# A change to a kernel

A Trainium2 kernel in Tile for eight cores. Each change is traced through the code before it is run; then its result is given, and at the end why.

## The inputs

From the reference program:

~~~python
kernel_name = 'mk_prb_d1_jaxref_r8_6d6c79'
~~~

The reference program's inputs, by name, type and shape, before any split over the cores:

~~~text
L0_attn_x: bfloat16 [4, 1024, 128]
L0_attn_in_proj_w: bfloat16 [256, 128]
L0_attn_in_proj_b: bfloat16 [256]
L0_attn_conv_w: bfloat16 [128, 1, 4]
L0_attn_conv_b: bfloat16 [128]
L0_attn_x_proj_w: bfloat16 [96, 128]
L0_attn_x_proj_b: bfloat16 [96]
L0_attn_dt_proj_w: bfloat16 [128, 64]
L0_attn_dt_proj_b: bfloat16 [128]
L0_attn_A_log: bfloat16 [1, 16]
L0_attn_D_param: bfloat16 [128]
L0_attn_out_proj_w: bfloat16 [128, 128]
L0_attn_out_proj_b: bfloat16 [128]
L0_attn_skip_proj_w: bfloat16 [128, 128]
L0_attn_skip_proj_b: bfloat16 [128]
L0_ffn_rms_w: bfloat16 [128]
L0_ffn_gate_w: bfloat16 [8, 128]
L0_ffn_W1: bfloat16 [8, 128, 512]
L0_ffn_b1: bfloat16 [8, 512]
L0_ffn_W2: bfloat16 [8, 512, 128]
L0_ffn_b2: bfloat16 [8, 128]
~~~

## The kernel

This version passes the check below.

~~~python
import numpy as np
import ml_dtypes
import concourse.bass as bass
from concourse import mybir
from concourse.libnrt import CoreAddress, logical_to_physical_core_id, get_dma_mask_from_physical
F32 = mybir.dt.float32
BF = mybir.dt.bfloat16
F16 = mybir.dt.float16
U32 = mybir.dt.uint32
I32 = mybir.dt.int32
AF = mybir.ActivationFunctionType
ALU = mybir.AluOpType
AX = mybir.AxisListType
ENG = mybir.EngineType
def input_shard_spec():
    return {
        "L0_attn_x": (("core_a", "core_b"), None, None),
        "L0_attn_A_log": (None, "hbm"),
    }
def kernel(tc, ins, outs):
    nc = tc.nc
    V, S, G, T, Y = nc.vector, nc.scalar, nc.gpsimd, nc.tensor, nc.sync
    out = outs[0]
    x = ins["L0_attn_x"]
    NS = 8
    PAD = 3
    NB = 15
    KS = (slice(0, 4), slice(4, 7), slice(7, 8))
    TS = ((0, 512), (512, 384), (896, 128))
    idn = np.eye(128, dtype=np.float32)
    def table(name, a):
        return nc.inline_tensor(np.ascontiguousarray(a).astype(ml_dtypes.bfloat16), name=name)
    sel = np.zeros((128, 2, 16), np.float32)
    for jj in range(2):
        for n in range(8):
            sel[64 + 8 * jj + n, jj, n] = 1.0
            sel[80 + 8 * jj + n, jj, 8 + n] = 1.0
    cmn = np.zeros((128, 4), np.float32)
    for t in range(3):
        for k in range(3 - t):
            cmn[k, t] = 1.0
    half01 = np.zeros((128, 128), np.float32)
    half01[0:2, :] = 0.5
    rep = lambda v: np.tile(np.asarray(v, np.float32)[None, :], (128, 1))
    tabA = table("tabA", np.concatenate([idn, sel.reshape(128, 32), cmn], axis=1))
    tabB = table("tabB", np.concatenate([np.triu(np.ones((128, 128)), 1), np.ones((128, 128)), rep(8 - np.arange(8)), rep(64 * np.arange(8)), rep(np.arange(16)), 0.5 * idn, half01, idn, 0 * idn, idn], axis=1))
    with (
        tc.sbuf_pool(name="cst", bufs=1) as cst,
        tc.sbuf_pool(name="big", bufs=1) as big,
        tc.sbuf_pool(name="wk", bufs=2) as wk,
        tc.psum_pool(name="pm", bufs=2) as pm,
        tc.psum_pool(name="ph", bufs=4) as ph,
        tc.psum_pool(name="pacc", bufs=2) as pacc,
        tc.manual_schedule(),
    ):
        xa = big.tile([128, 8, 128], BF, name="xa")
        w_in = cst.tile([128, 2, 128], BF, name="w_in")
        tA = cst.tile([128, 164], BF, name="tA")
        cw = cst.tile([128, 4], BF, name="cw")
        vec = cst.tile([128, 6], BF, name="vec")
        wx = cst.tile([96, 129], BF, name="wx")
        w_dt = cst.tile([128, 64], BF, name="w_dt")
        alog = cst.tile([128, NS], BF, name="alog")
        gw = cst.tile([8, 128], BF, name="gw")
        rmsb = cst.tile([8, 128], BF, name="rmsb")
        tB = cst.tile([128, 928], BF, name="tB")
        w_os = cst.tile([128, 2, 128], BF, name="w_os")
        brow = cst.tile([128, 128], BF, name="brow")
        b1p = cst.tile([128, 512], BF, name="b1p")
        b2p = cst.tile([128, 128], BF, name="b2p")
        W1 = big.tile([128, 8, 512], BF, name="W1")
        W2 = big.tile([128, 8, 512], BF, name="W2")
        col = lambda a: a.rearrange("(p o) -> p o", o=1)
        row = lambda a: a.rearrange("(o p) -> o p", o=1)
        wz = cst.tile([128, 512], BF, name="wz")
        V.memset(wz[:], 0.0)
        V.memset(b1p[:], 0.0)
        V.memset(brow[:], 0.0)
        V.memset(b2p[:], 0.0)
        S.preload_act_table_set("exp_and_others")
        Y.dma_start(out=xa[:, 0:4, :], in_=x[0, 0:512, :].rearrange("(p k) d -> p k d", k=4))
        S.dma_start(out=w_in[:], in_=ins["L0_attn_in_proj_w"].rearrange("(a p) d -> p a d", p=128))
        S.dma_start(out=cw[:], in_=ins["L0_attn_conv_w"].rearrange("d a k -> d (a k)"))
        Y.dma_start(out=tA[:], in_=tabA[:, :])
        Y.dma_start(out=xa[:, 4:7, :], in_=x[0, 512:896, :].rearrange("(p k) d -> p k d", k=3))
        Y.dma_start(out=xa[:, 7:8, :], in_=x[0, 896:1024, :].rearrange("(p k) d -> p k d", k=1))
        S.dma_start(out=alog[:], in_=ins["L0_attn_A_log"].rearrange("a n -> (a n)").partition_broadcast(128))
        Y.dma_start(out=vec[:, 0:2], in_=ins["L0_attn_in_proj_b"].rearrange("(a p) -> p a", p=128))
        Y.dma_start(out=vec[:, 2:3], in_=col(ins["L0_attn_conv_b"]))
        Y.dma_start(out=w_dt[:], in_=ins["L0_attn_dt_proj_w"][:, :])
        Y.dma_start(out=wx[:, 0:128], in_=ins["L0_attn_x_proj_w"][:, :])
        Y.dma_start(out=wx[:, 128:129], in_=col(ins["L0_attn_x_proj_b"]))
        Y.dma_start(out=gw[:], in_=ins["L0_ffn_gate_w"][:, :])
        Y.dma_start(out=rmsb[:], in_=ins["L0_ffn_rms_w"][:].partition_broadcast(8))
        Y.dma_start(out=vec[:, 3:4], in_=col(ins["L0_attn_dt_proj_b"]))
        Y.dma_start(out=tB[:], in_=tabB[:, :])
        Y.dma_start(out=vec[:, 4:5], in_=col(ins["L0_attn_D_param"]))
        Y.dma_start(out=vec[:, 5:6], in_=col(ins["L0_ffn_rms_w"]))
        for h in range(2):
            Y.dma_start(out=W1[:, 4 * h:4 * h + 4, :], in_=ins["L0_ffn_W1"][4 * h:4 * h + 4, :, :].rearrange("e d f -> d e f"))
        Y.dma_start(out=b1p[0:8, :], in_=ins["L0_ffn_b1"][:, :])
        Y.dma_start(out=b2p[0:8, :], in_=ins["L0_ffn_b2"][:, :])
        Y.dma_start(out=w_os[:, 0, :], in_=ins["L0_attn_out_proj_w"][:, :])
        Y.dma_start(out=w_os[:, 1, :], in_=ins["L0_attn_skip_proj_w"][:, :])
        Y.dma_start(out=brow[0:1, :], in_=row(ins["L0_attn_out_proj_b"]))
        Y.dma_start(out=brow[1:2, :], in_=row(ins["L0_attn_skip_proj_b"]))
        jy = Y.partition_id()
        ident = tA[:, 0:128]
        selt = tA[0:96, 128:160].rearrange("p (j n) -> p j n", j=2)
        cm = tA[0:3, 160:163]
        ustr, onesm, rv, m64, i16 = tB[:, 0:128], tB[:, 128:256], tB[:, 256:264], tB[:, 264:272], tB[:, 272:288]
        ihalf, h01 = tB[:, 288:416], tB[:, 416:544]
        t3 = tB[:, 544:928].rearrange("p (a m) -> p a m", a=3)
        pwarm = pm.tile([128, 512], F32, name="pwarm", tag="m")
        def warm(n):
            for _ in range(n):
                T.matmul(out=pwarm[:], lhsT=wz[:, 0:128], rhs=wz[:], start=True, stop=True)
        warm(5)
        jt = T.partition_id() % 2
        jg = G.partition_id() % 2
        warm(2)
        xnT = big.tile([128, PAD + 1024], BF, name="xnT")
        G.memset(xnT[:, 0:PAD], 0.0)
        mhalf = cst.tile([128, 4], F32, name="mhalf")
        G.memset(mhalf[:], -0.5)
        io = cst.tile([128, 64 * NB], F16, name="io")
        G.iota(io[:], pattern=[[1, 64 * NB]], base=0, channel_multiplier=0, allow_small_or_imprecise_dtypes=True)
        pidx = cst.tile([128, 1], F32, name="pidx")
        G.iota(pidx[:], pattern=[[0, 1]], base=0, channel_multiplier=1, allow_small_or_imprecise_dtypes=True)
        mv = cst.tile([128, 8, 2], F32, name="mv")
        rs = cst.tile([128, 8], F32, name="rs")
        xn = big.tile([128, 8, 128], BF, name="xn")
        cwf = cst.tile([128, 4], F32, name="cwf")
        vecf = cst.tile([128, 6], F32, name="vecf")
        aneg = cst.tile([128, NS], F32, name="aneg")
        wk4 = cst.tile([128, 4, 128], BF, name="wk4")
        wT = cst.tile([128, 5, 128], BF, name="wT")
        xrT = big.tile([128, 4, 128], BF, name="xrT")
        xc = big.tile([128, 1024], BF, name="xc")
        sres = big.tile([128, 1024], BF, name="sres")
        dl = big.tile([128, 1024], F32, name="dl")
        u = big.tile([128, 1024], BF, name="u")
        a = big.tile([128, NS, 1024], F32, name="a")
        dbu = big.tile([128, NS, 1024], BF, name="dbu")
        hst = big.tile([128, NS, 1024], BF, name="hst")
        send = big.tile([128, 8, 128], BF, name="send")
        got = big.tile([128, 8, 1024], BF, name="got")
        bcd = nc.dram_tensor("bcd", [2, 16, 512], BF)
        bcs = big.tile([128, 16, 1024], BF, name="bcs")
        bcv = [cst.tile([16, 512], BF, name=f"bcv{h}") for h in range(2)]
        def stats(h):
            st = wk.tile([128, 4, 6], F32, name=f"st{h}", tag="st")
            for q in range(4):
                V.bn_stats(out=st[:, q, :], in_=xa[:, 4 * h + q, :])
            for q in range(4):
                V.bn_aggr(out=mv[:, 4 * h + q, :], in_=st[:, q, :])
            sl = slice(4 * h, 4 * h + 4)
            V.tensor_scalar(out=rs[:, sl], in0=mv[:, sl, 1], scalar1=1e-5, scalar2=None, op0=ALU.add)
            G.tensor_tensor(out=rs[:, sl], in0=rs[:, sl], in1=mhalf[:], op=ALU.pow)
        def normalize(h, e):
            for q in range(4):
                i = 4 * h + q
                e.tensor_scalar(out=xn[:, i, :], in0=xa[:, i, :], scalar1=mv[:, i, 0:1], scalar2=rs[:, i:i + 1], op0=ALU.subtract, op1=ALU.mult)
        def turn(h):
            pt = pm.tile([128, 4, 128], BF, name=f"pt{h}", tag="m")
            for q in range(4):
                T.transpose(out=pt[:, q, :], in_=xn[:, 4 * h + q, :], identity=ident)
            return pt
        def conv(h):
            b = PAD + 512 * h
            z = pm.tile([128, 512], F32, name=f"z{h}", tag="m")
            for k in range(4):
                T.matmul(out=z[:], lhsT=wT[:, k, :], rhs=xnT[:, b - 3 + k:b + 509 + k], start=(k == 0), stop=(k == 3 and h == 1))
            if h == 0:
                T.matmul(out=z[:, 0:3], lhsT=nbT[:], rhs=cm, start=False, stop=True)
            return z
        def silu(h, z):
            S.activation(out=xc[:, 512 * h:512 * h + 512], in_=z[:], func=AF.Silu, bias=bconv[:, 0:1])
        def presid(h):
            b = PAD + 512 * h
            prs = ph.tile([128, 512], F32, name=f"prs{h}", tag="hp")
            T.matmul(out=prs[:], lhsT=wT[:, 4, :], rhs=xnT[:, b:b + 512], start=True, stop=True)
            return prs
        def resid(h, prs):
            S.activation(out=sres[:, 512 * h:512 * h + 512], in_=prs[:], func=AF.Silu, bias=vecf[:, 1:2])
        def pdt(h):
            p = pm.tile([128, 512], F32, name=f"pdt{h}", tag="m")
            T.matmul(out=p[:], lhsT=wcT[:], rhs=xc[:, 512 * h:512 * h + 512], start=True, stop=True)
            return p
        def softplus(h, p):
            S.activation(out=dl[:, 512 * h:512 * h + 512], in_=p[:], func=AF.Softplus, bias=bdt[:, 0:1])
        def prows(h):
            pb = pacc.tile([16, 512], F32, name=f"pb{h}", tag="yp")
            T.matmul(out=pb[:], lhsT=wbT[:], rhs=xc[:, 512 * h:512 * h + 512], start=True, stop=True)
            return pb
        def spread_rows(h, order):
            Y.dma_start(out=bcd[h, :, :], in_=bcv[h][:])
            for n0, w in order:
                Y.dma_start(out=bcs[:, n0:n0 + w, 512 * h:512 * h + 512], in_=bcd[h, n0:n0 + w, :].partition_broadcast(128))
        def decay(n, c):
            t0, L = TS[c]
            sl = slice(t0, t0 + L)
            S.activation(out=a[:, n, sl], in_=dl[:, sl], func=AF.Exp, scale=aneg[:, n:n + 1])
        def pre(c, n0, n1, e):
            t0, L = TS[c]
            sl = slice(t0, t0 + L)
            ub = u[:, sl].unsqueeze(1).broadcast_to([128, n1 - n0, L])
            e.tensor_tensor(out=dbu[:, n0:n1, sl], in0=bcs[:, n0:n1, sl], in1=ub, op=ALU.mult)
        ptx = ph.tile([128, 5, 128], BF, name="ptx", tag="hp")
        for k in range(4):
            T.transpose(out=ptx[:, k, :], in_=xa[:, bass.ds(4 * jt + k, 1), :].rearrange("p o d -> p (o d)"), identity=ident)
        stats(0)
        V.tensor_copy(out=cwf[:], in_=cw[:])
        for k in range(4):
            S.activation(out=wk4[:, k, :], in_=w_in[:, 0, :], func=AF.Copy, scale=cwf[:, k:k + 1])
        S.activation(out=aneg[:], in_=alog[:], func=AF.Exp)
        pw = ph.tile([128, 6, 128], BF, name="pw", tag="hp")
        T.transpose(out=pw[:, 4, :], in_=w_in[:, 1, :], identity=ident)
        for k in range(4):
            T.transpose(out=pw[:, k, :], in_=wk4[:, k, :], identity=ident)
        stats(1)
        S.copy(out=wT[:], in_=pw[:, 0:5, :])
        gf = cst.tile([8, 128], F32, name="gf")
        gm = cst.tile([8, 1], F32, name="gm")
        ghl = cst.tile([8, 2, 128], BF, name="ghl")
        normalize(0, V)
        pt0 = turn(0)
        pq = ph.tile([128, 512], F32, name="pq", tag="hp")
        pqb = pacc.tile([128, 1024], BF, name="pqb", tag="yp")
        wbT = cst.tile([128, 16], BF, name="wbT")
        bbc = cst.tile([16, 1], F32, name="bbc")
        wdT = cst.tile([64, 128], BF, name="wdT")
        wcT = cst.tile([128, 128], BF, name="wcT")
        bdt = cst.tile([128, 1], F32, name="bdt")
        sj = selt[:, bass.ds(jt, 1), :].rearrange("p o n -> p (o n)")
        cs = cst.tile([128, 1], F32, name="cs")
        nbw = cst.tile([128, 3], BF, name="nbw")
        bconv = cst.tile([128, 1], F32, name="bconv")
        nbT = cst.tile([3, 128], BF, name="nbT")
        xo = xnT[:, PAD:PAD + 512].rearrange("d (p k) -> d k p", k=4)
        V.tensor_copy(out=vecf[:, 0:3], in_=vec[:, 0:3])
        V.tensor_scalar(out=nbw[:], in0=cwf[:, 0:3], scalar1=vecf[:, 0:1], scalar2=-1.0, op0=ALU.mult, op1=ALU.mult)
        T.transpose(out=pqb[0:3, 128:256], in_=nbw[:, :], identity=ident)
        T.transpose(out=pqb[0:64, 0:128], in_=w_dt[:, :], identity=ident)
        T.matmul(out=pq[:, 0:16], lhsT=wx[:, 0:128], rhs=sj, start=True, stop=True)
        T.matmul(out=pq[0:16, 16:17], lhsT=sj, rhs=wx[:, 128:129], start=True, stop=True)
        V.tensor_copy(out=xo[:, 0:2, :], in_=pt0[:, 0:2, :])
        S.copy(out=xo[:, 2:4, :], in_=pt0[:, 2:4, :])
        S.preload_act_table_set("silu_and_others")
        V.tensor_copy(out=wdT[:], in_=pqb[0:64, 0:128])
        V.tensor_copy(out=nbT[:], in_=pqb[0:3, 128:256])
        z0 = conv(0)
        pc = pm.tile([128, 512], F32, name="pc", tag="m")
        T.matmul(out=pc[:, 0:128], lhsT=wx[0:64, 0:128], rhs=wdT[:], start=True, stop=True)
        T.matmul(out=pc[:, 128:129], lhsT=wdT[:], rhs=wx[0:64, 128:129], start=True, stop=True)
        prs0 = presid(0)
        V.reduce_sum(out=cs[:], in_=cwf[:], axis=AX.X)
        V.tensor_copy(out=wbT[:], in_=pq[:, 0:16])
        V.scalar_tensor_tensor(out=bconv[:], in0=cs[:], scalar=vecf[:, 0:1], in1=vecf[:, 2:3], op0=ALU.mult, op1=ALU.add)
        V.tensor_copy(out=bbc[:], in_=pq[0:16, 16:17])
        V.tensor_tensor(out=gf[:], in0=gw[:], in1=rmsb[:], op=ALU.mult)
        V.tensor_copy(out=xrT[:], in_=ptx[:, 0:4, :])
        V.reduce_sum(out=gm[:], in_=gf[:], axis=AX.X)
        V.tensor_copy(out=vecf[:, 3:4], in_=vec[:, 3:4])
        V.scalar_tensor_tensor(out=gf[:], in0=gm[:].broadcast_to([8, 128]), scalar=-1.0 / 128, in1=gf[:], op0=ALU.mult, op1=ALU.add)
        silu(0, z0)
        V.tensor_copy(out=wcT[:], in_=pc[:, 0:128])
        V.tensor_copy(out=ghl[:, 0, :], in_=gf[:])
        V.tensor_tensor(out=bdt[:], in0=pc[:, 128:129], in1=vecf[:, 3:4], op=ALU.add)
        V.tensor_tensor(out=ghl[:, 1, :], in0=gf[:], in1=ghl[:, 0, :], op=ALU.subtract)
        resid(0, prs0)
        S.preload_act_table_set("softplus")
        pdt0 = pdt(0)
        for i in range(2):
            T.transpose(out=ptx[:, 4, 8 * i:8 * i + 8], in_=ghl[:, i, :], identity=ident[0:8, 0:8])
        gT = cst.tile([128, 16], BF, name="gT")
        V.tensor_copy(out=gT[:], in_=ptx[:, 4, 0:16])
        pb0 = prows(0)
        pg = pacc.tile([128, 4, 8], F32, name="pg", tag="yp")
        for k in range(4):
            for i in range(2):
                T.matmul(out=pg[:, k, :], lhsT=xrT[:, k, :], rhs=gT[:, 8 * i:8 * i + 8], start=(i == 0), stop=(i == 1))
        softplus(0, pdt0)
        S.preload_act_table_set("exp_and_others")
        V.tensor_scalar(out=bcv[0][:], in0=pb0[:], scalar1=bbc[:, 0:1], scalar2=None, op0=ALU.add)
        spread_rows(0, ((0, 2), (8, 2), (2, 2), (10, 2), (4, 4), (12, 4)))
        for h in range(2):
            Y.dma_start(out=W2[:, 4 * h:4 * h + 4, :], in_=ins["L0_ffn_W2"][4 * h:4 * h + 4, :, :].rearrange("e (p a) d -> p e (a d)", a=4))
        G.tensor_scalar(out=aneg[:], in0=aneg[:], scalar1=-1.0, scalar2=None, op0=ALU.mult)
        normalize(1, G)
        own = bass.ds(4 * jg, 4)
        ms = cst.tile([128, 4], F32, name="ms")
        G.tensor_tensor(out=ms[:], in0=rs[:, own], in1=rs[:, own], op=ALU.mult)
        G.tensor_tensor(out=ms[:], in0=ms[:], in1=mv[:, own, 1], op=ALU.mult)
        r2 = cst.tile([128, 4], F32, name="r2")
        G.tensor_scalar(out=r2[:], in0=ms[:], scalar1=1e-6, scalar2=None, op0=ALU.add)
        G.tensor_tensor(out=r2[:], in0=r2[:], in1=mhalf[:], op=ALU.pow)
        rf = cst.tile([128, 4], F32, name="rf")
        G.tensor_tensor(out=rf[:], in0=rs[:, own], in1=r2[:], op=ALU.mult)
        xnr = big.tile([128, 4, 128], BF, name="xnr")
        G.tensor_tensor(out=xnr[:], in0=xn[:, own, :], in1=r2[:].unsqueeze(2).broadcast_to([128, 4, 128]), op=ALU.mult)
        pt1 = turn(1)
        pwarm = ph.tile([128, 512], F32, name="pwarm2", tag="hp")
        for _ in range(4):
            T.matmul(out=pwarm[:], lhsT=wz[:, 0:128], rhs=wz[:], start=True, stop=True)
        V.tensor_copy(out=vecf[:, 4:6], in_=vec[:, 4:6])
        diagD = cst.tile([128, 128], BF, name="diagD")
        G.tensor_scalar(out=diagD[:], in0=ihalf, scalar1=vecf[:, 4:5], scalar2=None, op0=ALU.mult)
        lg = cst.tile([128, 4, 8], F32, name="lg")
        V.tensor_copy(out=lg[:], in_=pg[:])
        mx = cst.tile([128, 4], F32, name="mx")
        V.reduce_max(out=mx[:], in_=lg[:], axis=AX.X)
        b8 = lambda t: t[:].unsqueeze(2).broadcast_to([128, 4, 8])
        oh = cst.tile([128, 4, 8], F32, name="oh")
        rvb = rv.unsqueeze(1).broadcast_to([128, 4, 8])
        V.tensor_tensor(out=oh[:], in0=lg[:], in1=b8(mx), op=ALU.is_equal)
        V.tensor_tensor(out=lg[:], in0=lg[:], in1=b8(mx), op=ALU.subtract)
        V.tensor_tensor(out=oh[:], in0=oh[:], in1=rvb, op=ALU.mult)
        V.tensor_tensor(out=u[:, 0:512], in0=dl[:, 0:512], in1=xc[:, 0:512], op=ALU.mult)
        m2 = cst.tile([128, 4], F32, name="m2")
        V.reduce_max(out=m2[:], in_=oh[:], axis=AX.X)
        G.tensor_tensor(out=lg[:], in0=lg[:], in1=b8(rf), op=ALU.mult)
        ohb = cst.tile([128, 4, 8], BF, name="ohb")
        V.tensor_tensor(out=ohb[:], in0=rvb, in1=b8(m2), op=ALU.is_equal)
        pr = pacc.tile([128, 5, 8], F32, name="pr", tag="yp")
        T.matmul(out=pr[:], lhsT=wz[:, 0:128], rhs=wz[:, 0:40], start=True, stop=False)
        T.matmul(out=pr[:, 0:4, :], lhsT=ustr, rhs=ohb[:], start=False, stop=False)
        for g in range(4):
            T.matmul(out=pr[:, g + 1:5, :], lhsT=onesm, rhs=ohb[:, g:g + 1, :].broadcast_to([128, 4 - g, 8]), start=False, stop=(g == 3))
        for n in range(2):
            decay(n, 0)
        for n in range(2, 4):
            decay(n, 0)
        x1 = lambda c: xnT[:, PAD + TS[c][0]:PAD + TS[c][0] + TS[c][1]].rearrange("d (p k) -> d k p", k=TS[c][1] // 128)
        V.tensor_copy(out=x1(1), in_=pt1[:, 0:3, :])
        V.tensor_copy(out=x1(2), in_=pt1[:, 3:4, :])
        z1 = conv(1)
        for _ in range(5):
            T.matmul(out=pwarm[:], lhsT=wz[:, 0:128], rhs=wz[:], start=True, stop=True)
        nbm = cst.tile([128, 8, 8], F32, name="nbm")
        V.tensor_tensor(out=nbm[:], in0=pr[:, 4, :].unsqueeze(2).broadcast_to([128, 8, 8]), in1=m64.unsqueeze(1).broadcast_to([128, 8, 8]), op=ALU.is_gt)
        nb = cst.tile([128, 8], F32, name="nb")
        V.reduce_sum(out=nb[:], in_=nbm[:], axis=AX.X)
        ci = cst.tile([128, 8], F32, name="ci")
        V.tensor_tensor_scan(out=ci[:], data0=onesm[:, 0:8], data1=nb[:], initial=0.0, op0=ALU.mult, op1=ALU.add)
        bex = cst.tile([128, 8], F32, name="bex")
        V.tensor_tensor(out=bex[:], in0=ci[:], in1=nb[:], op=ALU.subtract)
        cmp = cst.tile([128, 16, 8], F32, name="cmp")
        V.tensor_tensor(out=cmp[:], in0=i16.unsqueeze(2).broadcast_to([128, 16, 8]), in1=ci[:].unsqueeze(1).broadcast_to([128, 16, 8]), op=ALU.is_ge)
        ps = cst.tile([128, 4, 8], F32, name="ps")
        V.scalar_tensor_tensor(out=ps[:], in0=bex[:].unsqueeze(1).broadcast_to([128, 4, 8]), scalar=64.0, in1=pr[:, 0:4, :], op0=ALU.mult, op1=ALU.add)
        eb = cst.tile([128, 16], F32, name="eb")
        V.reduce_sum(out=eb[:], in_=cmp[:], axis=AX.X)
        V.tensor_tensor(out=ps[:], in0=ps[:], in1=ohb[:], op=ALU.mult)
        ebi = cst.tile([128, 16], I32, name="ebi")
        V.tensor_scalar(out=ebi[:], in0=eb[:], scalar1=7.0, scalar2=None, op0=ALU.min)
        pos = cst.tile([128, 4], F32, name="pos")
        V.reduce_sum(out=pos[:], in_=ps[:], axis=AX.X)
        ohs = cst.tile([128, 16], BF, name="ohs")
        V.tensor_scalar(out=ohs[:], in0=eb[:], scalar1=7.0, scalar2=pidx[:, 0:1], op0=ALU.min, op1=ALU.is_equal)
        gp = big.tile([128, 7, 128], BF, name="gp")
        G.memset(gp[:].bitcast(U32), 0)
        G.memset(got[:, :, 896:1024].bitcast(U32), 0)
        posi = cst.tile([128, 4], I32, name="posi")
        G.tensor_copy(out=posi[:], in_=pos[:])
        P = big.tile([128, 4, 64 * NB], BF, name="P")
        for g in range(4):
            V.tensor_scalar(out=P[:, g, :], in0=io[:], scalar1=pos[:, g:g + 1], scalar2=None, op0=ALU.is_equal)
        pre(0, 0, 1, V)
        pre(0, 1, 2, V)
        HB = ((0, 8), (8, 7))
        xg = big.tile([128, 64 * NB], BF, name="xg")
        pxgs = []
        for b0, nbk in HB:
            sl = slice(64 * b0, 64 * (b0 + nbk))
            pxg = ph.tile([128, 64 * nbk], F32, name=f"pxg{b0}", tag="hp")
            for g in range(4):
                T.matmul(out=pxg[:], lhsT=xnr[:, g, :], rhs=P[:, g, sl], start=(g == 0), stop=(g == 3))
            pxgs.append((sl, pxg))
        for n in range(4, 8):
            decay(n, 0)
        S.activation(out=lg[:], in_=lg[:], func=AF.Exp)
        for sl, pxg in pxgs:
            S.activation(out=xg[:, sl], in_=pxg[:], func=AF.Copy, scale=vecf[:, 5:6])
        S.preload_act_table_set("silu_and_others")
        _, ev = nc.values_load_multi_w_load_instructions(ebi[0:1, 0:NB], engines=[ENG.PE], min_val=0, max_val=7, skip_runtime_bounds_check_because="clamped to 7 by the min above")
        W1v = W1[:].rearrange("d e (p a) -> d e a p", a=4)
        b1v = b1p[:].rearrange("e (p a) -> e a p", a=4)
        hsb = big.tile([128, 4, 64 * NB], BF, name="hsb")
        ysb = big.tile([64, 16, 128], BF, name="ysb")
        y2d = nc.dram_tensor("y2d", [64 * NB, 128], BF)
        def up(hf, q):
            b0, nbk = HB[hf]
            hp = ph.tile([128, 64 * nbk], F32, name="hp", tag="hp")
            T.matmul(out=hp[:], lhsT=b1v[:, q, :], rhs=ohs[:, b0:b0 + nbk].unsqueeze(2).broadcast_to([128, nbk, 64]), start=True, stop=False)
            for b in range(nbk):
                T.matmul(out=hp[:, 64 * b:64 * b + 64], lhsT=W1v[:, bass.ds(ev[b0 + b], 1), q, :].rearrange("d o p -> d (o p)"), rhs=xg[:, 64 * (b0 + b):64 * (b0 + b + 1)], start=False, stop=(b == nbk - 1))
            S.activation(out=hsb[:, q, 64 * b0:64 * (b0 + nbk)], in_=hp[:], func=AF.Silu)
        y2s = {}
        def down(b):
            i, k = b // 4, b % 4
            if k == 0:
                y2s[i] = ph.tile([64, 4, 128], F32, name=f"y2{i}", tag="hp")
            o = y2s[i][:, k, :]
            T.matmul(out=o, lhsT=ohs[:, b:b + 1].broadcast_to([128, 64]), rhs=b2p[:], start=True, stop=False)
            for q in range(4):
                T.matmul(out=o, lhsT=hsb[:, q, 64 * b:64 * b + 64], rhs=W2[:, bass.ds(ev[b], 1), 128 * q:128 * q + 128].rearrange("f o d -> f (o d)"), start=False, stop=(q == 3))
            if k == 3 or b == NB - 1:
                S.copy(out=ysb[:, 4 * i:4 * i + k + 1, :], in_=y2s[i][:, 0:k + 1, :])
                Y.dma_start(out=y2d[256 * i:256 * i + 64 * (k + 1), :].rearrange("(g p) d -> p g d", p=64), in_=ysb[:, 4 * i:4 * i + k + 1, :])
        def scan(c, n0, n1):
            t0, L = TS[c]
            for n in range(n0, n1):
                init = 0.0 if c == 0 else hst[:, n, t0 - 1:t0]
                V.tensor_tensor_scan(out=hst[:, n, t0:t0 + L], data0=a[:, n, t0:t0 + L], data1=dbu[:, n, t0:t0 + L], initial=init, op0=ALU.mult, op1=ALU.add)
        def post(c, n0, n1, e):
            t0, L = TS[c]
            e.tensor_tensor(out=dbu[:, n0:n1, t0:t0 + L], in0=hst[:, n0:n1, t0:t0 + L], in1=bcs[:, 8 + n0:8 + n1, t0:t0 + L], op=ALU.mult)
        def y0(c, pool, tag):
            t0, L = TS[c]
            yp = pool.tile([128, L], F32, name=f"yp{c}", tag=tag)
            T.matmul(out=yp[:], lhsT=diagD[:], rhs=xc[:, t0:t0 + L], start=True, stop=False)
            return yp
        def ysum(c, n0, n1, yp):
            for n in range(n0, n1):
                T.matmul(out=yp[:], lhsT=ident, rhs=dbu[:, n, TS[c][0]:TS[c][0] + TS[c][1]], start=False, stop=(n == NS - 1))
        ygs, pos_ = {}, {}
        def gated(c, yp):
            t0, L = TS[c]
            yg = cst.tile([128, L], BF, name=f"yg{c}")
            V.tensor_tensor(out=yg[:], in0=yp[:], in1=sres[:, t0:t0 + L], op=ALU.mult)
            ygs[c] = yg
        def po_begin(c, pool, tag):
            t0, L = TS[c]
            sl = KS[c]
            K = sl.stop - sl.start
            xk = xnT[:, PAD + t0:PAD + t0 + L].rearrange("d (p k) -> d k p", k=K)
            po = pool.tile([128, K, 128], F32, name=f"po{c}", tag=tag)
            T.matmul(out=po[:], lhsT=ihalf, rhs=xa[:, sl, :], start=True, stop=False)
            T.matmul(out=po[:], lhsT=h01, rhs=brow[:].unsqueeze(1).broadcast_to([128, K, 128]), start=False, stop=False)
            for k in range(K):
                T.matmul(out=po[:, k, :], lhsT=xk[:, k, :], rhs=wT2[:, 1, :], start=False, stop=False)
            pos_[c] = po
        def po_ffn(c, last):
            sl = KS[c]
            K = sl.stop - sl.start
            g0 = sl.start % 4
            for k in range(K):
                T.matmul(out=pos_[c][:, k, :], lhsT=dsc[:, 1 if c else 0, g0 + k, :], rhs=ffg[:, g0 + k, :], start=False, stop=(last and k == K - 1))
        def po_ssm(c, last):
            K = KS[c].stop - KS[c].start
            yk = ygs[c][:].rearrange("d (p k) -> d k p", k=K)
            for k in range(K):
                T.matmul(out=pos_[c][:, k, :], lhsT=yk[:, k, :], rhs=wT2[:, 0, :], start=False, stop=(last and k == K - 1))
        sm = cst.tile([128, 4], F32, name="sm")
        dsc = big.tile([128, 2, 4, 128], BF, name="dsc")
        for n0 in (2, 4, 6):
            pre(0, n0, n0 + 2, G)
        pw2 = pm.tile([128, 2, 128], BF, name="pw2", tag="m")
        for i in range(2):
            T.transpose(out=pw2[:, i, :], in_=w_os[:, i, :], identity=ident)
        wT2 = cst.tile([128, 2, 128], BF, name="wT2")
        silu(1, z1)
        for q in range(3):
            up(0, q)
        pb1 = prows(1)
        pdt1 = pdt(1)
        up(0, 3)
        for q in range(4):
            up(1, q)
        prs1 = presid(1)
        resid(1, prs1)
        S.preload_act_table_set("softplus")
        softplus(1, pdt1)
        S.preload_act_table_set("exp_and_others")
        scan(0, 0, 2)
        post(0, 0, 2, V)
        V.reduce_sum(out=sm[:], in_=lg[:], axis=AX.X)
        scan(0, 2, 3)
        V.reciprocal(out=sm[:], in_=sm[:])
        scan(0, 3, 4)
        V.tensor_scalar(out=bcv[1][:], in0=pb1[:], scalar1=bbc[:, 0:1], scalar2=None, op0=ALU.add)
        spread_rows(1, ((0, 4), (4, 4), (8, 4), (12, 4)))
        n = 0
        for c, k, b0, b1 in ((1, 2, 0, 4), (1, 1, 4, 8), (1, 1, 8, 12), (1, 2, 12, NB)):
            for _ in range(k):
                decay(n, c)
                n += 1
            for b in range(b0, b1):
                down(b)
        decay(n, 1)
        n += 1
        S.copy(out=wT2[:, 0, :], in_=pw2[:, 0, :])
        S.mul(out=wT2[:, 1, :], in_=pw2[:, 1, :], mul=0.5)
        while n < 16:
            decay(n % 8, 1 + n // 8)
            n += 1
        for i in range(2):
            G.tensor_tensor(out=dsc[:, i, :, :], in0=t3[:, bass.ds(jg + i, 1), :].broadcast_to([128, 4, 128]), in1=sm[:].unsqueeze(2).broadcast_to([128, 4, 128]), op=ALU.mult)
        post(0, 2, 4, G)
        scan(0, 4, 6)
        post(0, 4, 6, G)
        scan(0, 6, 7)
        scan(0, 7, 8)
        post(0, 6, 8, V)
        V.tensor_tensor(out=u[:, 512:1024], in0=dl[:, 512:1024], in1=xc[:, 512:1024], op=ALU.mult)
        pre(1, 2, 4, G)
        pre(1, 4, 8, G)
        pre(2, 0, 8, G)
        pre(1, 0, 2, V)
        yp0 = y0(0, pacc, "yp")
        for n0 in (0, 2, 4, 6):
            ysum(0, n0, n0 + 2, yp0)
        scan(1, 0, 4)
        post(1, 0, 4, V)
        ffg = big.tile([128, 4, 128], BF, name="ffg")
        for g in range(4):
            G.indirect_dma_start(out=ffg[:, g, :], out_offset=None, in_=y2d[:, :], in_offset=bass.IndirectOffsetOnAxis(ap=posi[:, g:g + 1], axis=0))
        yp1 = y0(1, pacc, "yp")
        ysum(1, 0, 4, yp1)
        po_begin(0, pm, "m")
        po_begin(1, pm, "m")
        po_begin(2, ph, "hp")
        yp2 = y0(2, ph, "hp")
        pwt = ph.tile([128, 512], F32, name="pwt", tag="hp")
        def busy(n):
            for _ in range(n):
                T.matmul(out=pwt[:], lhsT=wz[:, 0:128], rhs=wz[:], start=True, stop=True)
        def route(arm, r, to):
            tgt = logical_to_physical_core_id(arm.logical - r + to, 0)
            ca = CoreAddress.from_physical(tgt)
            return dict(pid=ca.pnc, routing_id=ca.rid, dma_engine_mask=get_dma_mask_from_physical(arm.pa.phys, tgt))
        def engines(arm, r, frm):
            src = logical_to_physical_core_id(arm.logical - r + frm, 0)
            return bin(get_dma_mask_from_physical(src, arm.pa.phys)).count("1")
        flat = lambda t: t.rearrange("p k d -> p (k d)")
        gsl = [slice(128 * k.start, 128 * k.stop) for k in KS]
        part = [cst.tile([128, KS[c].stop - KS[c].start, 128], BF, name=f"part{c}") for c in range(2)]
        with tc.collective(replica_groups=[list(range(8))], shared_outs=[got[:], gp[:]], sems=5) as cc:
            busy(4)
            scan(1, 4, 8)
            gated(0, yp0)
            po_ssm(0, True)
            S.copy(out=part[0][:], in_=pos_[0][:])
            for arm in tc.SwitchCoreId([ENG.Pool], n=128):
                r = arm.logical % 8
                if r % 2:
                    cc.remote_dma(flat(gp[:, KS[0], :]), flat(part[0][:]), remote_sem=cc.sems[0], **route(arm, r, r - 1))
                else:
                    cc.wait_entry_barrier(synchronizes=[got[:], gp[:]])
            post(1, 4, 8, V)
            busy(2)
            ysum(1, 4, 8, yp1)
            scan(2, 0, 4)
            gated(1, yp1)
            busy(2)
            po_ssm(1, True)
            S.copy(out=part[1][:], in_=pos_[1][:])
            for arm in tc.SwitchCoreId([ENG.Pool], n=128):
                r = arm.logical % 8
                if r % 2 == 0:
                    cc.wait_inc(cc.sems[0], engines(arm, r, r + 1), acquire=[gp[:, KS[0], :]])
                    cc.remote_dma(flat(gp[:, KS[1], :]), flat(part[1][:]), remote_sem=cc.sems[1], **route(arm, r, r + 1))
            post(2, 0, 4, V)
            ysum(2, 0, 4, yp2)
            scan(2, 4, 8)
            post(2, 4, 8, V)
            T.matmul(out=pos_[0][:], lhsT=ident, rhs=part[0][:], start=True, stop=False)
            T.matmul(out=pos_[0][:], lhsT=ident, rhs=gp[:, KS[0], :], start=False, stop=False)
            po_ffn(0, True)
            S.copy(out=send[:, KS[0], :], in_=pos_[0][:])
            T.matmul(out=pos_[1][:], lhsT=ident, rhs=part[1][:], start=True, stop=False)
            po_ffn(1, False)
            po_ffn(2, False)
            busy(2)
            ysum(2, 4, 8, yp2)
            gated(2, yp2)
            po_ssm(2, True)
            V.tensor_copy(out=send[:, KS[2], :], in_=pos_[2][:])
            for arm in tc.SwitchCoreId([ENG.Pool], n=128):
                r = arm.logical % 8
                if r % 2:
                    cc.wait_inc(cc.sems[1], engines(arm, r, r - 1), acquire=[gp[:, KS[1], :]])
            T.matmul(out=pos_[1][:], lhsT=ident, rhs=gp[:, KS[1], :], start=False, stop=True)
            S.copy(out=send[:, KS[1], :], in_=pos_[1][:])
            for arm in tc.SwitchCoreId([ENG.Pool], n=128):
                r = arm.logical % 8
                if r:
                    for c in (r % 2, 2):
                        cc.remote_dma(got[:, r, gsl[c]], flat(send[:, KS[c], :]), remote_sem=cc.sems[2 + c], **route(arm, r, 0))
                else:
                    for c, frm in ((0, (2, 4, 6)), (1, (1, 3, 5, 7)), (2, range(1, 8))):
                        cc.wait_inc(cc.sems[2 + c], sum(engines(arm, r, f) for f in frm), acquire=[got[:, f, gsl[c]] for f in frm])
        gq = got[:].rearrange("p (b h) t -> p b h t", h=2)
        fin = cst.tile([128, 4, 128], BF, name="fin")
        V.tensor_tensor(out=fin[:, 0, :], in0=send[:, 7, :], in1=got[:, 1, gsl[2]], op=ALU.add)
        V.tensor_tensor(out=fin[:, 1:4, :], in0=gq[:, 1:4, 0, gsl[2]], in1=gq[:, 1:4, 1, gsl[2]], op=ALU.add)
        for arm in tc.Switch({ENG.SP: jy}, n=8):
            if arm:
                continue
            oc = lambda b, c: out[b, TS[c][0]:TS[c][0] + TS[c][1], :].rearrange("b (p k) d -> p b (k d)", k=TS[c][1] // 128)
            Y.dma_start(out=oc(slice(0, 1), 0), in_=flat(send[:, KS[0], :]).unsqueeze(1))
            Y.dma_start(out=oc(slice(1, 4), 0), in_=gq[:, 1:4, 0, gsl[0]])
            Y.dma_start(out=oc(slice(0, 4), 1), in_=gq[:, :, 1, gsl[1]])
            Y.dma_start(out=oc(slice(0, 4), 2), in_=fin[:])
~~~

## The check

Each version is built for the chip and then run in the instruction-level simulator with its race detector on. The run must end, and the outputs must be finite and agree with the reference within bounds. A version can fail by a data race, a semaphore race, a deadlock, NaN or inf, wrong values, a read of memory that it has not written, or a refusal by the build. The simulator fills memory that was never written with NaN and refuses most reads of bytes that still belong to an earlier tile. Tile gives a tile its slot at its first write; tiles of one tag take their slots in the order in which the code first writes them, while other ready work may be reordered; a deadlock over slots is found when the kernel is built.

## Change 1, to the kernel above

~~~diff
--- before.py
+++ after.py
@@ -157,10 +157,9 @@
             sl = slice(4 * h, 4 * h + 4)
             V.tensor_scalar(out=rs[:, sl], in0=mv[:, sl, 1], scalar1=1e-5, scalar2=None, op0=ALU.add)
             G.tensor_tensor(out=rs[:, sl], in0=rs[:, sl], in1=mhalf[:], op=ALU.pow)
-        def normalize(h, e):
-            for q in range(4):
-                i = 4 * h + q
-                e.tensor_scalar(out=xn[:, i, :], in0=xa[:, i, :], scalar1=mv[:, i, 0:1], scalar2=rs[:, i:i + 1], op0=ALU.subtract, op1=ALU.mult)
+        def norm1(h, q, e):
+            i = 4 * h + q
+            e.tensor_scalar(out=xn[:, i, :], in0=xa[:, i, :], scalar1=mv[:, i, 0:1], scalar2=rs[:, i:i + 1], op0=ALU.subtract, op1=ALU.mult)
         def turn(h):
             pt = pm.tile([128, 4, 128], BF, name=f"pt{h}", tag="m")
             for q in range(4):
@@ -183,8 +182,8 @@
             return prs
         def resid(h, prs):
             S.activation(out=sres[:, 512 * h:512 * h + 512], in_=prs[:], func=AF.Silu, bias=vecf[:, 1:2])
-        def pdt(h):
-            p = pm.tile([128, 512], F32, name=f"pdt{h}", tag="m")
+        def pdt(h, pool, tag):
+            p = pool.tile([128, 512], F32, name=f"pdt{h}", tag=tag)
             T.matmul(out=p[:], lhsT=wcT[:], rhs=xc[:, 512 * h:512 * h + 512], start=True, stop=True)
             return p
         def softplus(h, p):
@@ -194,7 +193,6 @@
             T.matmul(out=pb[:], lhsT=wbT[:], rhs=xc[:, 512 * h:512 * h + 512], start=True, stop=True)
             return pb
         def spread_rows(h, order):
-            Y.dma_start(out=bcd[h, :, :], in_=bcv[h][:])
             for n0, w in order:
                 Y.dma_start(out=bcs[:, n0:n0 + w, 512 * h:512 * h + 512], in_=bcd[h, n0:n0 + w, :].partition_broadcast(128))
         def decay(n, c):
@@ -223,7 +221,8 @@
         gf = cst.tile([8, 128], F32, name="gf")
         gm = cst.tile([8, 1], F32, name="gm")
         ghl = cst.tile([8, 2, 128], BF, name="ghl")
-        normalize(0, V)
+        for q in range(4):
+            norm1(0, q, V)
         pt0 = turn(0)
         pq = ph.tile([128, 512], F32, name="pq", tag="hp")
         pqb = pacc.tile([128, 1024], BF, name="pqb", tag="yp")
@@ -244,12 +243,19 @@
         T.transpose(out=pqb[0:64, 0:128], in_=w_dt[:, :], identity=ident)
         T.matmul(out=pq[:, 0:16], lhsT=wx[:, 0:128], rhs=sj, start=True, stop=True)
         T.matmul(out=pq[0:16, 16:17], lhsT=sj, rhs=wx[:, 128:129], start=True, stop=True)
-        V.tensor_copy(out=xo[:, 0:2, :], in_=pt0[:, 0:2, :])
-        S.copy(out=xo[:, 2:4, :], in_=pt0[:, 2:4, :])
+        V.tensor_copy(out=xo[:], in_=pt0[:])
+        norm1(1, 3, V)
+        norm1(1, 2, V)
+        for q in range(2):
+            norm1(1, q, G)
         S.preload_act_table_set("silu_and_others")
-        V.tensor_copy(out=wdT[:], in_=pqb[0:64, 0:128])
-        V.tensor_copy(out=nbT[:], in_=pqb[0:3, 128:256])
+        S.copy(out=nbT[:], in_=pqb[0:3, 128:256])
+        S.copy(out=wdT[:], in_=pqb[0:64, 0:128])
+        S.copy(out=xrT[:], in_=ptx[:, 0:4, :])
         z0 = conv(0)
+        pt1 = ph.tile([128, 4, 128], BF, name="pt1", tag="hp")
+        for q in (3, 2, 0, 1):
+            T.transpose(out=pt1[:, q, :], in_=xn[:, 4 + q, :], identity=ident)
         pc = pm.tile([128, 512], F32, name="pc", tag="m")
         T.matmul(out=pc[:, 0:128], lhsT=wx[0:64, 0:128], rhs=wdT[:], start=True, stop=True)
         T.matmul(out=pc[:, 128:129], lhsT=wdT[:], rhs=wx[0:64, 128:129], start=True, stop=True)
@@ -259,35 +265,50 @@
         V.scalar_tensor_tensor(out=bconv[:], in0=cs[:], scalar=vecf[:, 0:1], in1=vecf[:, 2:3], op0=ALU.mult, op1=ALU.add)
         V.tensor_copy(out=bbc[:], in_=pq[0:16, 16:17])
         V.tensor_tensor(out=gf[:], in0=gw[:], in1=rmsb[:], op=ALU.mult)
-        V.tensor_copy(out=xrT[:], in_=ptx[:, 0:4, :])
+        V.tensor_copy(out=vecf[:, 3:4], in_=vec[:, 3:4])
         V.reduce_sum(out=gm[:], in_=gf[:], axis=AX.X)
-        V.tensor_copy(out=vecf[:, 3:4], in_=vec[:, 3:4])
+        x1 = lambda c: xnT[:, PAD + TS[c][0]:PAD + TS[c][0] + TS[c][1]].rearrange("d (p k) -> d k p", k=TS[c][1] // 128)
+        V.tensor_copy(out=x1(2), in_=pt1[:, 3:4, :])
         V.scalar_tensor_tensor(out=gf[:], in0=gm[:].broadcast_to([8, 128]), scalar=-1.0 / 128, in1=gf[:], op0=ALU.mult, op1=ALU.add)
+        V.tensor_copy(out=x1(1), in_=pt1[:, 0:3, :])
+        V.tensor_copy(out=ghl[:, 0, :], in_=gf[:])
         silu(0, z0)
+        V.tensor_tensor(out=ghl[:, 1, :], in0=gf[:], in1=ghl[:, 0, :], op=ALU.subtract)
         V.tensor_copy(out=wcT[:], in_=pc[:, 0:128])
-        V.tensor_copy(out=ghl[:, 0, :], in_=gf[:])
         V.tensor_tensor(out=bdt[:], in0=pc[:, 128:129], in1=vecf[:, 3:4], op=ALU.add)
-        V.tensor_tensor(out=ghl[:, 1, :], in0=gf[:], in1=ghl[:, 0, :], op=ALU.subtract)
         resid(0, prs0)
+        pb0 = prows(0)
+        S.activation(out=bcv[0][:], in_=pb0[:], func=AF.Identity, bias=bbc[:, 0:1])
+        gT = cst.tile([128, 16], BF, name="gT")
+        pg = pacc.tile([128, 4, 8], F32, name="pg", tag="yp")
+        z1 = pm.tile([128, 512], F32, name="z1", tag="m")
+        for k in range(4):
+            T.matmul(out=z1[:], lhsT=wT[:, k, :], rhs=xnT[:, PAD + 509 + k:PAD + 1021 + k], start=(k == 0), stop=(k == 3))
+            if k == 1:
+                for i in range(2):
+                    T.transpose(out=pqb[:, 256 + 8 * i:264 + 8 * i], in_=ghl[:, i, :], identity=ident[0:8, 0:8])
+                V.tensor_copy(out=gT[:], in_=pqb[:, 256:272])
+            if k == 2:
+                for m in range(4):
+                    for i in range(2):
+                        T.matmul(out=pg[:, m, :], lhsT=xrT[:, m, :], rhs=gT[:, 8 * i:8 * i + 8], start=(i == 0), stop=(i == 1))
+        silu(1, z1)
         S.preload_act_table_set("softplus")
-        pdt0 = pdt(0)
-        for i in range(2):
-            T.transpose(out=ptx[:, 4, 8 * i:8 * i + 8], in_=ghl[:, i, :], identity=ident[0:8, 0:8])
-        gT = cst.tile([128, 16], BF, name="gT")
-        V.tensor_copy(out=gT[:], in_=ptx[:, 4, 0:16])
-        pb0 = prows(0)
-        pg = pacc.tile([128, 4, 8], F32, name="pg", tag="yp")
-        for k in range(4):
-            for i in range(2):
-                T.matmul(out=pg[:, k, :], lhsT=xrT[:, k, :], rhs=gT[:, 8 * i:8 * i + 8], start=(i == 0), stop=(i == 1))
+        pdt0 = pdt(0, pm, "m")
+        pb1 = prows(1)
+        pdt1 = pdt(1, ph, "hp")
         softplus(0, pdt0)
+        softplus(1, pdt1)
         S.preload_act_table_set("exp_and_others")
-        V.tensor_scalar(out=bcv[0][:], in0=pb0[:], scalar1=bbc[:, 0:1], scalar2=None, op0=ALU.add)
-        spread_rows(0, ((0, 2), (8, 2), (2, 2), (10, 2), (4, 4), (12, 4)))
+        Y.dma_start(out=bcd[0, :, :], in_=bcv[0][:])
+        spread_rows(0, ((0, 2), (2, 2)))
+        Y.dma_start(out=bcd[1, :, :], in_=bcv[1][:])
+        spread_rows(0, ((8, 2), (4, 4), (10, 2), (12, 4)))
+        spread_rows(1, ((0, 4),))
         for h in range(2):
             Y.dma_start(out=W2[:, 4 * h:4 * h + 4, :], in_=ins["L0_ffn_W2"][4 * h:4 * h + 4, :, :].rearrange("e (p a) d -> p e (a d)", a=4))
+        spread_rows(1, ((4, 4), (8, 4), (12, 4)))
         G.tensor_scalar(out=aneg[:], in0=aneg[:], scalar1=-1.0, scalar2=None, op0=ALU.mult)
-        normalize(1, G)
         own = bass.ds(4 * jg, 4)
         ms = cst.tile([128, 4], F32, name="ms")
         G.tensor_tensor(out=ms[:], in0=rs[:, own], in1=rs[:, own], op=ALU.mult)
@@ -299,7 +320,6 @@
         G.tensor_tensor(out=rf[:], in0=rs[:, own], in1=r2[:], op=ALU.mult)
         xnr = big.tile([128, 4, 128], BF, name="xnr")
         G.tensor_tensor(out=xnr[:], in0=xn[:, own, :], in1=r2[:].unsqueeze(2).broadcast_to([128, 4, 128]), op=ALU.mult)
-        pt1 = turn(1)
         pwarm = ph.tile([128, 512], F32, name="pwarm2", tag="hp")
         for _ in range(4):
             T.matmul(out=pwarm[:], lhsT=wz[:, 0:128], rhs=wz[:], start=True, stop=True)
@@ -316,7 +336,6 @@
         V.tensor_tensor(out=oh[:], in0=lg[:], in1=b8(mx), op=ALU.is_equal)
         V.tensor_tensor(out=lg[:], in0=lg[:], in1=b8(mx), op=ALU.subtract)
         V.tensor_tensor(out=oh[:], in0=oh[:], in1=rvb, op=ALU.mult)
-        V.tensor_tensor(out=u[:, 0:512], in0=dl[:, 0:512], in1=xc[:, 0:512], op=ALU.mult)
         m2 = cst.tile([128, 4], F32, name="m2")
         V.reduce_max(out=m2[:], in_=oh[:], axis=AX.X)
         G.tensor_tensor(out=lg[:], in0=lg[:], in1=b8(rf), op=ALU.mult)
@@ -327,14 +346,11 @@
         T.matmul(out=pr[:, 0:4, :], lhsT=ustr, rhs=ohb[:], start=False, stop=False)
         for g in range(4):
             T.matmul(out=pr[:, g + 1:5, :], lhsT=onesm, rhs=ohb[:, g:g + 1, :].broadcast_to([128, 4 - g, 8]), start=False, stop=(g == 3))
-        for n in range(2):
-            decay(n, 0)
-        for n in range(2, 4):
-            decay(n, 0)
-        x1 = lambda c: xnT[:, PAD + TS[c][0]:PAD + TS[c][0] + TS[c][1]].rearrange("d (p k) -> d k p", k=TS[c][1] // 128)
-        V.tensor_copy(out=x1(1), in_=pt1[:, 0:3, :])
-        V.tensor_copy(out=x1(2), in_=pt1[:, 3:4, :])
-        z1 = conv(1)
+        decay(0, 0)
+        decay(1, 0)
+        S.activation(out=lg[:], in_=lg[:], func=AF.Exp)
+        decay(2, 0)
+        V.tensor_scalar(out=bcv[1][:], in0=pb1[:], scalar1=bbc[:, 0:1], scalar2=None, op0=ALU.add)
         for _ in range(5):
             T.matmul(out=pwarm[:], lhsT=wz[:, 0:128], rhs=wz[:], start=True, stop=True)
         nbm = cst.tile([128, 8, 8], F32, name="nbm")
@@ -361,12 +377,13 @@
         gp = big.tile([128, 7, 128], BF, name="gp")
         G.memset(gp[:].bitcast(U32), 0)
         G.memset(got[:, :, 896:1024].bitcast(U32), 0)
+        G.tensor_tensor(out=u[:, 0:512], in0=dl[:, 0:512], in1=xc[:, 0:512], op=ALU.mult)
         posi = cst.tile([128, 4], I32, name="posi")
         G.tensor_copy(out=posi[:], in_=pos[:])
         P = big.tile([128, 4, 64 * NB], BF, name="P")
         for g in range(4):
             V.tensor_scalar(out=P[:, g, :], in0=io[:], scalar1=pos[:, g:g + 1], scalar2=None, op0=ALU.is_equal)
-        pre(0, 0, 1, V)
+        pre(0, 0, 1, G)
         pre(0, 1, 2, V)
         HB = ((0, 8), (8, 7))
         xg = big.tile([128, 64 * NB], BF, name="xg")
@@ -377,11 +394,12 @@
             for g in range(4):
                 T.matmul(out=pxg[:], lhsT=xnr[:, g, :], rhs=P[:, g, sl], start=(g == 0), stop=(g == 3))
             pxgs.append((sl, pxg))
-        for n in range(4, 8):
+        for i, (sl, pxg) in enumerate(pxgs):
+            S.activation(out=xg[:, sl], in_=pxg[:], func=AF.Copy, scale=vecf[:, 5:6])
+            decay(3 + i, 0)
+        for n in range(5, 8):
             decay(n, 0)
-        S.activation(out=lg[:], in_=lg[:], func=AF.Exp)
-        for sl, pxg in pxgs:
-            S.activation(out=xg[:, sl], in_=pxg[:], func=AF.Copy, scale=vecf[:, 5:6])
+        decay(0, 1)
         S.preload_act_table_set("silu_and_others")
         _, ev = nc.values_load_multi_w_load_instructions(ebi[0:1, 0:NB], engines=[ENG.PE], min_val=0, max_val=7, skip_runtime_bounds_check_because="clamped to 7 by the min above")
         W1v = W1[:].rearrange("d e (p a) -> d e a p", a=4)
@@ -446,32 +464,24 @@
             K = sl.stop - sl.start
             g0 = sl.start % 4
             for k in range(K):
-                T.matmul(out=pos_[c][:, k, :], lhsT=dsc[:, 1 if c else 0, g0 + k, :], rhs=ffg[:, g0 + k, :], start=False, stop=(last and k == K - 1))
+                T.matmul(out=pos_[c][:, k, :], lhsT=dsc[:, 4 if c == 2 else g0 + k, :], rhs=ffg[:, g0 + k, :], start=False, stop=(last and k == K - 1))
         def po_ssm(c, last):
             K = KS[c].stop - KS[c].start
             yk = ygs[c][:].rearrange("d (p k) -> d k p", k=K)
             for k in range(K):
                 T.matmul(out=pos_[c][:, k, :], lhsT=yk[:, k, :], rhs=wT2[:, 0, :], start=False, stop=(last and k == K - 1))
         sm = cst.tile([128, 4], F32, name="sm")
-        dsc = big.tile([128, 2, 4, 128], BF, name="dsc")
+        dsc = big.tile([128, 5, 128], BF, name="dsc")
         for n0 in (2, 4, 6):
             pre(0, n0, n0 + 2, G)
+        G.tensor_tensor(out=u[:, 512:1024], in0=dl[:, 512:1024], in1=xc[:, 512:1024], op=ALU.mult)
         pw2 = pm.tile([128, 2, 128], BF, name="pw2", tag="m")
         for i in range(2):
             T.transpose(out=pw2[:, i, :], in_=w_os[:, i, :], identity=ident)
         wT2 = cst.tile([128, 2, 128], BF, name="wT2")
-        silu(1, z1)
-        for q in range(3):
-            up(0, q)
-        pb1 = prows(1)
-        pdt1 = pdt(1)
-        up(0, 3)
-        for q in range(4):
-            up(1, q)
-        prs1 = presid(1)
-        resid(1, prs1)
-        S.preload_act_table_set("softplus")
-        softplus(1, pdt1)
+        for hf in range(2):
+            for q in range(4):
+                up(hf, q)
         S.preload_act_table_set("exp_and_others")
         scan(0, 0, 2)
         post(0, 0, 2, V)
@@ -479,10 +489,8 @@
         scan(0, 2, 3)
         V.reciprocal(out=sm[:], in_=sm[:])
         scan(0, 3, 4)
-        V.tensor_scalar(out=bcv[1][:], in0=pb1[:], scalar1=bbc[:, 0:1], scalar2=None, op0=ALU.add)
-        spread_rows(1, ((0, 4), (4, 4), (8, 4), (12, 4)))
-        n = 0
-        for c, k, b0, b1 in ((1, 2, 0, 4), (1, 1, 4, 8), (1, 1, 8, 12), (1, 2, 12, NB)):
+        n = 1
+        for c, k, b0, b1 in ((1, 1, 0, 4), (1, 1, 4, 8), (1, 1, 8, 12), (1, 2, 12, NB)):
             for _ in range(k):
                 decay(n, c)
                 n += 1
@@ -495,15 +503,15 @@
         while n < 16:
             decay(n % 8, 1 + n // 8)
             n += 1
-        for i in range(2):
-            G.tensor_tensor(out=dsc[:, i, :, :], in0=t3[:, bass.ds(jg + i, 1), :].broadcast_to([128, 4, 128]), in1=sm[:].unsqueeze(2).broadcast_to([128, 4, 128]), op=ALU.mult)
+        S.preload_act_table_set("silu_and_others")
+        G.tensor_tensor(out=dsc[:, 0:4, :], in0=ident.unsqueeze(1).broadcast_to([128, 4, 128]), in1=sm[:].unsqueeze(2).broadcast_to([128, 4, 128]), op=ALU.mult)
+        G.tensor_tensor(out=dsc[:, 4:5, :], in0=t3[:, bass.ds(jg + 1, 1), :], in1=sm[:, 3:4].unsqueeze(2).broadcast_to([128, 1, 128]), op=ALU.mult)
         post(0, 2, 4, G)
         scan(0, 4, 6)
         post(0, 4, 6, G)
         scan(0, 6, 7)
         scan(0, 7, 8)
         post(0, 6, 8, V)
-        V.tensor_tensor(out=u[:, 512:1024], in0=dl[:, 512:1024], in1=xc[:, 512:1024], op=ALU.mult)
         pre(1, 2, 4, G)
         pre(1, 4, 8, G)
         pre(2, 0, 8, G)
@@ -522,6 +530,7 @@
         po_begin(1, pm, "m")
         po_begin(2, ph, "hp")
         yp2 = y0(2, ph, "hp")
+        resid(1, presid(1))
         pwt = ph.tile([128, 512], F32, name="pwt", tag="hp")
         def busy(n):
             for _ in range(n):
~~~

### Trace

1. The hunks in order.
 - `normalize` becomes `norm1(h, q, e)`, one 128-column block of `xn` per call.
 - `pdt` takes a pool and tag. `spread_rows` loses its `bcd[h]` store.
 - `norm1(0, q, V)` runs for q 0..3.
 - `xo` is one V copy. `norm1(1, …)` is split over V and G. S copies `nbT`, `wdT`, `xrT`. `pt1` moves to `ph`/"hp" and is written early.
 - `x1(1)` and `x1(2)` copies move up. `bcv[0]` comes from S. `z1` is written inline, with `ghl` transposes into `pqb[:, 256:272]` and `pg` matmuls between its taps. `silu(1)`, `pb1`, `pdt1`, `softplus(1)` move up. The `bcd` stores are now explicit, for halves 0 and 1.
 - `turn(1)` and the V multiply for `u[:, 0:512]` go. `Exp` of `lg` and the `bcv[1]` write move to just after the routing matmuls.
 - `u` halves go to G. `pre(0, 0, 1)` goes to G. Decays are reordered, with `decay(0, 1)` early.
 - `dsc` shrinks from [128, 2, 4, 128] to [128, 5, 128]. The old late block (silu, prows, pdt, resid, softplus) goes. `resid(1, presid(1))` comes after `yp2`.

2. `norm1` order. `norm1(1, 3, V)` reads `mv[:, 7, :]` and `rs[:, 7:8]`, both written by `stats(1)` earlier in the code. All four q values 3, 2, 0, 1 are covered, so `xn` blocks 4..7 are written before the `pt1` transposes. G touches only SBUF here. Closed.

3. Tag "m" (two banks): pwarm, pt0, z0, pc, z1, pdt0, pw2, po0, po1. `z1` needs `z0` or `pc` released. `z0` is released by `silu(0, z0)`, which needs `bconv` from V. V's work before that needs `pt1` and `pq`, both earlier on TensorE than `z1`. `pdt0` then takes the bank of `pc`, released by `wcT` and `bdt`. No cycle.

4. Tag "hp" (four banks): ptx, pw, pq, pt1, prs0, pdt1, pwarm2, pxg0, pxg8, and so on. `prs0` is the fifth. `ptx` is released by S's `xrT` copy and `pw` by the `wT` copy, both ahead of it. Could the old `ptx[:, 4, …]` use hold it longer? Those transposes now go to `pqb`, so it does not. At the end `po2`, `yp2`, `prs1`, `pwt` are four tiles for four banks, once the last `y2` copies have run. Closed.

5. Tag "yp" (two banks): pqb, pb0, pg, pb1, pr, yp0, yp1. `pg` is first written at k == 2, after `V.tensor_copy(out=gT[:], in_=pqb[:, 256:272])`, the last reader of `pqb`. `pb1` waits for `pb0`, released by S's write of `bcv[0]`. `pr` waits for `pg`, released by the copy to `lg`. The V write of `bcv[1]` that releases `pb1` stands behind `ohb`, and `pr` does not need it. Closed.

6. `z1` accumulates across the inserted transposes and `pg` matmuls. Could their start flags clear its bits? The Trainium skill's PSUM page limits the clearing to the bank the output lies in, and `z1` holds a separate bank from `pqb` and `pg`. The two `pg` matmuls per m use disjoint columns and finish each m before the next begins. Its taps read `xnT` from PAD+509 to PAD+1024, all written by `xo` and the two `x1` copies. Values hold.

7. The `bcv` rows. For half 0: `S.activation(out=bcv[0][:], in_=pb0[:], func=AF.Identity, bias=bbc[:, 0:1])`, later `Y.dma_start(out=bcd[0, :, :], in_=bcv[0][:])`. Write, then read; sound.
 For half 1, the store stands right after the first two `spread_rows(0, …)` transfers: `Y.dma_start(out=bcd[1, :, :], in_=bcv[1][:])`. Who writes `bcv[1]` before it? S's activation names only `bcv[0]`, and there is no memset of either tile. The sole writer is `V.tensor_scalar(out=bcv[1][:], in0=pb1[:], scalar1=bbc[:, 0:1], scalar2=None, op0=ALU.add)`, now placed after `decay(2, 0)`, following the router and `pr` matmuls. That is later in the code than the store.
 Dependencies are taken from the order in which the code issues accesses, so the V write becomes a write after the DMA's read, not its producer. Nothing makes the store wait for the rows.

8. Could the later write still be what the DMA meets? Tile orders the write behind the read of the same tile. The store therefore sees 16 × 512 bf16 elements that no instruction has filled. Since a slot comes with the first write, at this read the tile has no earlier write to give it one. Whether the builder or the simulator notices is not in the printed lines; both are the same fault, a read of a tile before its first write. Had the read gone through, NaN would spread via `bcd[1]` into `bcs[:, :, 512:1024]`, then into `dbu` by `pre(1, …)`, and into the output.

9. `dsc`. Chunk 0 on odd cores and chunk 1 on even cores now carry an ungated FFN term. The send loop uses `for c in (r % 2, 2)`, so even cores ship chunk 0 and odd ones chunk 1; core 0 stores its own chunk 0. The ungated parts are never shipped, and `part[1]` is copied before `po_ffn(1, False)`. Chunk 2 uses `dsc[:, 4, :]` with `t3[jg + 1]`: zero on even, identity on odd, scaled by `sm[:, 3:4]`, matching token block 7 % 4 = 3. Values hold.

10. Decay count: `decay(0, 1)` is early, then n starts at 1. The loop takes 1+1+1+2 to n = 6, one more gives 7, then 7 and 8..15. All of `a` is covered once. `Exp` of `lg` follows G's multiply by `rf` and precedes the `sm` sum. `u[:, 0:512]` on G precedes both `pre(0, 0, 1, G)` and `pre(0, 1, 2, V)`; `u[:, 512:1024]` precedes every `pre(1, …)`. `sres` second half is written before `gated(1, yp1)`. All closed.

11. Weighing. Slots, accumulation, gating and decay counts hold. One fault stands, and it is certain on every schedule: the store of `bcv[1]` is issued before the only write of that tile. The forecast is a failure as a read of memory never written, met at that DMA or when its tile is looked up; a NaN downstream would come only after it.

Verdict before the run: it reads memory that it has not written, or goes out of bounds (chance of passing: 3 in 100).

### Result

The version read memory that it had not written, or went out of bounds.

~~~text
concourse.bass_interp.WorkerFailure: Worker process crashed during simulation: 1 (exit code 1), 2 (exit code 1), 3 (exit code 1), 4 (exit code 1), 5 (exit code 1), 6 (exit code 1), 7 (exit code 1), 8 (exit code 1)
Worker 1 raised RuntimeError: Attempt to read data for sbuf tensor bcv1_205 (id: 48) accessed memory that's uninitialized
(The other workers' errors are in this exception's `raised`, and on stderr.)
~~~

## Trying a fix

Step 7 found this fault: worker 1's uninitialized sbuf tensor bcv1_205 (id: 48) is `bcv[1]`, read by the store into `bcd[1, :, :]`. All eight workers crashed. The repair issues the sole write, after `pb1`, ahead of that store.

~~~diff
--- before.py
+++ after.py
@@ -303,4 +303,5 @@
         Y.dma_start(out=bcd[0, :, :], in_=bcv[0][:])
         spread_rows(0, ((0, 2), (2, 2)))
+        V.tensor_scalar(out=bcv[1][:], in0=pb1[:], scalar1=bbc[:, 0:1], scalar2=None, op0=ALU.add)
         Y.dma_start(out=bcd[1, :, :], in_=bcv[1][:])
         spread_rows(0, ((8, 2), (4, 4), (10, 2), (12, 4)))
@@ -351,5 +352,4 @@
         S.activation(out=lg[:], in_=lg[:], func=AF.Exp)
         decay(2, 0)
-        V.tensor_scalar(out=bcv[1][:], in0=pb1[:], scalar1=bbc[:, 0:1], scalar2=None, op0=ALU.add)
         for _ in range(5):
             T.matmul(out=pwarm[:], lhsT=wz[:, 0:128], rhs=wz[:], start=True, stop=True)
~~~

The store now follows a write of all 16 × 512 elements and waits for it. The V write needs `pb1` and `bbc`; `pb1` needs `silu(1, z1)` and the bank that S's write of `bcv[0]` frees, and none of these waits for later V work, so no slot cycle arises. No tile is added. What remains is a second fault hidden by the early stop, in the reordered slots or the reshaped `dsc`; those recount clean. Chance of passing: 88 in 100.

The patched version passed the check.

The pass confirms that the store of `bcv[1]` needed its write ahead of it, and the patch cures the fault; it was not run on a chip. All the change's hoisted DMAs keep their places. V now waits for `pb1` before the router work on `lg` and `oh`. Moving only the two half-1 parts, store and `spread_rows(1, …)`, behind the old V write is another place; it was not tried.

## Why change 1 failed

The rule that decides comes from the language: the dependencies that Tile takes from the access history follow code order, so in straight code they hold a read behind the writes that stand before it, not behind a later one. In the original kernel the V write of `bcv[1]` preceded `spread_rows(1, …)`, which contained the store. On a chip the unpatched store would send whatever SBUF held into `bcd[1]`, hence into the output (inferred, not run).

The trace in hindsight. The forecast of the failure was right, and step 7 decided it.

Two details are false. Step 6 says "The two `pg` matmuls per m use disjoint columns": both write `pg[:, m, :]` and accumulate there; only different m have disjoint columns. Step 3 counts `pt1` among what V needs before `bconv`: the copies out of `pt1` stand after `bconv` in V's order, so `silu(0, z0)` does not wait for them. Both conclusions stand.

The result settles step 8's doubt: the simulator, not the build, refused the read. The conclusions on slots, `dsc` and decays in steps 3 to 6, 9 and 10 fit the patched version, which passed with those lines. One detail of step 5 changed with the patch: the V write that releases `pb1` now stands ahead of `ohb`, and no slot cycle came of it.

To carry over. When a change moves a read earlier, as here a store taken out of a helper, or moves a write later, find the write of each tile the read takes and check that it still stands before the read in the code.
